# A change to a kernel

A Trainium2 kernel in raw Bass. Each change is traced through the code before it is run; then its result is given, and at the end why.

## The inputs

From the reference program:

~~~python
kernel_name = 'mk_prb_d1_jaxref_r8_bfec6f'
_drawn_inputs = setup_inputs
def setup_inputs(seed: int=0):
    np.random.seed(seed)
    _w = jnp.asarray
    def _L0_attn_setup():
        import jax, jax.numpy as jnp
        import numpy as np
        HEAD_NUM = 16
        NEG_BIG = 1000000.0
        key = jax.random.key(seed)
        ks = jax.random.split(key, 5)
        E = 128
        B, S = (1, 512)
        x = jax.random.normal(ks[0], (B, S, E), dtype=jnp.float32)
        W1 = jax.random.normal(ks[1], (E, 3 * E), dtype=jnp.float32) * (1.0 / np.sqrt(E))
        b1 = jax.random.normal(ks[2], (3 * E,), dtype=jnp.float32) * 0.02
        Wp = jax.random.normal(ks[3], (E, E), dtype=jnp.float32) * (1.0 / np.sqrt(E))
        bp = jax.random.normal(ks[4], (E,), dtype=jnp.float32) * 0.02
        return {'x': x, 'W1': W1, 'b1': b1, 'Wp': Wp, 'bp': bp}
    _L0_attn_in = _L0_attn_setup()
    def _L0_ffn_setup():
        import jax, jax.numpy as jnp
        import numpy as np
        TOP_K = 2
        def _ffn(x, gw, uw, dw):
            return jax.nn.silu(x @ gw.T) * (x @ uw.T) @ dw.T
        key = jax.random.key(seed)
        ks = jax.random.split(key, 8)
        w = lambda k, shape: jax.random.normal(k, shape, jnp.float32) * 0.02
        return dict(x=jax.random.normal(ks[0], (4, 256, 128), jnp.float32), gate_w=w(ks[1], (8, 128)), expert_gate=w(ks[2], (8, 352, 128)), expert_up=w(ks[3], (8, 352, 128)), expert_down=w(ks[4], (8, 128, 352)), shared_gate=w(ks[5], (352, 128)), shared_up=w(ks[6], (352, 128)), shared_down=w(ks[7], (128, 352)))
    _L0_ffn_in = _L0_ffn_setup()
    _d = {'L0_attn_x': _L0_attn_in['x'], 'L0_attn_W1': _L0_attn_in['W1'], 'L0_attn_b1': _L0_attn_in['b1'], 'L0_attn_Wp': _L0_attn_in['Wp'], 'L0_attn_bp': _L0_attn_in['bp'], 'L0_ffn_gate_w': _L0_ffn_in['gate_w'], 'L0_ffn_expert_gate': _L0_ffn_in['expert_gate'], 'L0_ffn_expert_up': _L0_ffn_in['expert_up'], 'L0_ffn_expert_down': _L0_ffn_in['expert_down'], 'L0_ffn_shared_gate': _L0_ffn_in['shared_gate'], 'L0_ffn_shared_up': _L0_ffn_in['shared_up'], 'L0_ffn_shared_down': _L0_ffn_in['shared_down']}
    _x0 = _d['L0_attn_x']
    _d['L0_attn_x'] = jax.random.normal(jax.random.fold_in(jax.random.key(seed), 1), (8, 512, 128), dtype=_x0.dtype)
    del _x0
    return _d
def setup_inputs(seed=0):
    import zlib
    import numpy as np
    out = dict(_drawn_inputs(seed))
    spreads = {}
    factors = {'L0_attn_b1': 17.328,
     'L0_attn_bp': 15.961,
     'L0_ffn_gate_w': 8.0,
     'L0_ffn_expert_gate': 8.0,
     'L0_ffn_expert_up': 8.0,
     'L0_ffn_expert_down': 8.0,
     'L0_ffn_shared_gate': 5.959,
     'L0_ffn_shared_up': 5.908,
     'L0_ffn_shared_down': 5.937}
    for name, (base, spread) in spreads.items():
        noise = np.random.default_rng([zlib.crc32(name.encode()), seed]).standard_normal(out[name].shape)
        drawn = base * np.exp(spread * noise) if base else spread * noise
        out[name] = jnp.asarray(drawn.astype(out[name].dtype))
    for name, factor in factors.items():
        out[name] = (out[name] * factor).astype(out[name].dtype)
    return out
~~~

## The kernel

This version passes the check below. Parts that the changes do not touch are left out, as marked.

~~~python
from contextlib import ExitStack
import concourse.bass as bass
from concourse import mybir
F32 = mybir.dt.float32
F32R = mybir.dt.float32r
BF16 = mybir.dt.bfloat16
I32 = mybir.dt.int32
U32 = mybir.dt.uint32
ALU = mybir.AluOpType
ACT = mybir.ActivationFunctionType
AX = mybir.AxisListType
P = 128
E = 128
B, S = 8, 512
T = B * S
H = 16
D = E // H
NB = S // P
NT = T // P
HG = 4
NG = H // HG
NX = 8
F = 352
FC = 3
FR = F - 2 * P
NTILE = 2 * T // P + NX
SLOTS = NTILE * P
ER = E + 1
NPAIR = NTILE // 2
PR = 2 * P
NOWHERE = 4
SCALE = float(D) ** -0.5
EPS = 1e-5
NEG = -1.0e30
NU = 11
ST_KB = [0, 0, 0, 0, 1, 1, 1, 1, 2, 2, 3]
ST_HEADS = [[0], [1], [2], [3], [0], [1], [2], [3], [0, 1], [2, 3], [0, 1, 2, 3]]
MX_QB = [0, 1, 1, 2, 2, 2, 2, 3, 3, 3, 3]
MX_HEADS = [[0, 1, 2, 3], [0, 1], [2, 3], [0], [1], [2], [3], [0], [1], [2], [3]]
UB = NG * NU
AHEAD = NU + 6
AV_UNITS = [4, 8, 10, 11]
PRIME_AO, PRIME_T, PRIME_F, PRIME_ATOUT, PRIME_A = 1, 2, 1, 1, 1
PRIME_HID, PRIME_HIDT, PRIME_Y = 1, 2, 3
def attention_moe_kernel(nc, x, w_qkv, b_qkv, w_out, b_out, gate_w, e_gu, e_down, s_gu, s_down, out):
    x_tok = x.rearrange("b s e -> (b s) e")
    out_tok = out.rearrange("b s e -> (b s) e")
    q_rows = nc.dram_tensor("q_rows", [H, 3 * D, S], F32, kind="Internal").ap()
    k_rows = nc.dram_tensor("k_rows", [H, 3 * D, S], F32, kind="Internal").ap()
    sorted_x = nc.dram_tensor("sorted_x", [SLOTS, ER], F32, kind="Internal").ap()
    y_tok = nc.dram_tensor("y_tok", [NOWHERE + 2 * T, E], F32, kind="Internal").ap()
    att_T = nc.dram_tensor("att_T", [B, E, S], F32, kind="Internal").ap()
    with ExitStack() as ctx:
        def sb(name, shape, dt=F32, stack=ctx):
            return stack.enter_context(nc.sbuf_tensor(name, shape, dt))
        def ps(name, shape, stack=ctx):
            return stack.enter_context(nc.psum_tensor(name, shape, F32))
        def sem(name):
            return ctx.enter_context(nc.semaphore(name))
# ... lines 60 to 62 left out
        before = sb("before", [P, P], BF16)
# ... lines 64 to 78 left out
        columns = sb("columns", [1, NPAIR + 2, 4], I32)
        lg = sb("lg", [P, NT, NX])
        bn = sb("bn", [P, NT, 6])
        mv = sb("mv", [P, NT, 2])
# ... lines 83 to 91 left out
        def batch_buffers(i):
            q_bd[i] = sb(f"q_bd{i}", [P, H, S], F32R, attn)
            k_st[i] = sb(f"k_st{i}", [P, NG, S], F32R, attn)
            v32[i] = sb(f"v32_{i}", [P, NB, H, 32], F32, attn)
# ... lines 96 to 127 left out
        inv_sum = sb("inv_sum", [P, NB * HG], F32, attn)
        first = ExitStack()
        x_all = sb("x_all", [P, NT, E], F32, first)
        first.close()
        probs = sb("probs", [P, NU, S], F32, attn)
        attn.close()
# ... lines 134 to 168 left out
        ffn.close()
        bank = [ps(f"bank{i}", [P, S]) for i in range(8)]
        st_bank, mx_bank, av_bank = [bank[0], bank[1], bank[4]], bank[2:4], bank[5]
        first_mx_bank = [bank[2], bank[3], bank[4]]
        row_bank, proj_bank = bank[6], bank[7]
        x_ld = [sem(f"x_ld{i}") for i in range(4)]
        ones_ld = [sem(f"ones_ld{i}") for i in range(2)]
# ... lines 176 to 182 left out
        vec_p, stat1, o_half = sem("vec_p"), sem("stat1"), sem("o_half")
        xn_done, xT_done, xnT_done = sem("xn_done"), sem("xT_done"), sem("xnT_done")
        lg_done, lg_kept = sem("lg_done"), sem("lg_kept")
        vec = sem("vec")
        z_ready, e_ready, hot_ready, count_done, counts_kept, base_ready, routed = (
# ... lines 188 to 211 left out
        def half(b, par, n):
            if isinstance(b, int):
                return (b + n) // 2
            return b[1] + (par + n) // 2
        def at(b, par):
            return b if isinstance(b, int) else 2 * b[1] + par
        def shift(t, par, d):
            if isinstance(t, int):
                return t + d, (t + d) % 2
            return ("r", t[1] + (par + d) // 2), (par + d) % 2
        def qkv_bank(b, c):
            return row_bank if isinstance(b, int) and b == 0 and c == 1 else proj_bank
        def sums_of(b, par):
            return o_last if isinstance(b, int) and b == B - 1 else o_sb[par]
        def res_bank_of(b):
            return bank[0] if isinstance(b, int) and b == B - 1 else bank[6]
        def held(engine, value):
            return value if isinstance(value, int) else engine.snap(value)
        def loads_of(t):
            return t.rearrange("(g j) r t -> j r g t", j=HG)
# ... lines 232 to 241 left out
            def constant_rows(par):
                for g in range(NG):
                    sp.dma_start(k_st[par][P - 1:P, g, :].bitcast(F32), one_row[:]).then_inc(ones_ld[par], 16)
# ... lines 245 to 262 left out
            def max_row_in(b, par, g):
                n = at(b, par)
                sp.wait_ge(m_ready, sp.snap(NG * n + g + 1))
                sp.dma_start(q_bd[par][P - 1:P, HG * g:HG * (g + 1), :].bitcast(F32), m_row[g][:].bitcast(F32)).then_inc(m_ld[g], 16)
# ... lines 267 to 296 left out
            def attention(b, par, more, more2):
                n = at(b, par)
                nxt, _ = shift(b, par, 1)
                nxt2, _ = shift(b, par, 2)
                max_row_in(b, par, NG - 1)
                if more:
                    max_row_in(nxt, 1 - par, 0)
                if more2:
                    sp.wait_ge(qk_ld[1 - par], sp.snap(16 * 2 * HG * (half(b, par, 1) + 1)))
                    split_rows_out(nxt2, par)
                if more:
                    max_row_in(nxt, 1 - par, 1)
                if more2:
                    sp.wait_ge(st_done[NU - 1], sp.snap(NG * (n + 1)))
                    split_rows_in(nxt2, par)
                elif more:
                    expert_weights()
                if more:
                    max_row_in(nxt, 1 - par, 2)
                dst = sp.snap(n * E) if not isinstance(n, int) else n * E
                sp.wait_ge(aT_ready, sp.snap(n + 1 + PRIME_ATOUT))
                sp.dma_start(att_T.rearrange("b e s -> (b e) s")[bass.ds(dst, E), :], a_T[:]).then_inc(aT_st, 16)
# ... lines 319 to 324 left out
            def pair_rows(t, n):
                start = sp.snap(n * PR) if not isinstance(n, int) else n * PR
                return t[bass.ds(start, PR), :].rearrange("(k p) e -> p k e", p=P)
# ... lines 328 to 331 left out
            def expert_pair(t, par):
                n = at(t, par)
                sp.wait_ge(xg_tr, sp.snap(n + 1))
                sp.wait_ge(y_rows_kept, sp.snap(n + 1))
                sp.dma_start(xg[par][:], pair_rows(sorted_x, n + 2)).then_inc(xg_ld[par], 16)
# ... lines 337 to 339 left out
            def attention_in(b, par):
                n = at(b, par)
                src = n * E if isinstance(n, int) else sp.snap(n * E)
                sp.dma_start(a_in[par][:], att_T.rearrange("b e s -> (b e) s")[bass.ds(src, E), :]).then_inc(a_ld[par], 16)
            def residual_in(b, par):
                n = at(b, par)
                tok = n * S if isinstance(n, int) else sp.snap(n * S)
                sp.dma_start(x_in[par][:], x_tok[bass.ds(tok, S), :].rearrange("(n p) e -> p n e", p=P)).then_inc(r_ld[par], 16)
# ... lines 348 to 353 left out
            def last_out(b, par):
                n = at(b, par)
                tok = n * S if isinstance(n, int) else sp.snap(n * S)
                sp.wait_ge(o_sum, sp.snap(n + 1))
                sp.dma_start(out_tok[bass.ds(tok, S), :].rearrange("(n p) e -> p n e", p=P), sums_of(b, par)[:]).then_inc(o_st[par], 16)
# ... lines 359 to 378 left out
        def _(pool):
# ... lines 380 to 409 left out
            def link(ins):
                chain[0] += 1
                ins.then_inc(vec_r, 1)
                pool.wait_ge(vec_r, chain[0])
            def over_experts(out, t, op):
                link(pool.tensor_tensor(four[:], t[:, :, 0:4], t[:, :, 4:8], op))
                link(pool.tensor_tensor(two[:], four[:, :, 0:2], four[:, :, 2:4], op))
                link(pool.tensor_tensor(out, two[:, :, 0], two[:, :, 1], op))
            def mask_block(n, g, kb):
                first = ([0] + AV_UNITS)[kb]
                for u in range(first, AV_UNITS[kb]):
                    pool.wait_ge(exp_done[u], n * NG + g + 1)
                heads = len(ST_HEADS[first])
                w = S - kb * P
                diag = probs[:, first:AV_UNITS[kb], 0:heads * w].rearrange("p u (h w) -> p u h w", h=heads)[:, :, :, 0:P]
                pool.affine_select(out=diag, in_=diag, compare_op=ALU.is_ge, fill=0.0, base=0,
                                   pattern=[[0, HG // heads], [0, heads], [1, P]], channel_multiplier=-1).then_inc(masked[kb], 1)
            for kb in range(NB):
                mask_block(0, 0, kb)
            def sum_rows():
                pool.wait_ge(base_ready, 1)
                link(pool.tensor_tensor(slot[:], counts[:, 0], base_row[:, None, :].broadcast_to(each), ALU.add))
                link(pool.tensor_tensor(slot[:], slot[:], upto[:], ALU.add))
                link(pool.tensor_tensor(slot[:], slot[:], counts[:, 1], ALU.subtract))
            def choose_rows(c):
                link(pool.tensor_tensor(hot[c][:], hot[c][:], slot[:], ALU.mult))
                over_experts(slot_f[:, c, :], hot[c], ALU.add)
            def keep_slots():
                pool.tensor_copy(slot_idx[:], slot_f[:]).then_inc(routed, 1)
                pool.wait_ge(routed, 1)
                pool.wait_ge(fill_done, 32)
            def number_rows(c):
                pool.iota(xn_rows[:, :, E:ER], pattern=[[P, NT], [0, 1]], base=NOWHERE + c * T, channel_multiplier=1,
                          allow_small_or_imprecise_dtypes=True).then_inc(rows_numbered, 1)
                pool.wait_ge(rows_numbered, c + 1)
# ... lines 445 to 471 left out
                (wout_hi[:], wout_lo[:], wout[:]), (sdn_hi[:, 0:2], sdn_lo[:, 0:2], sdn[:, 0:2]),
                (sdn_hi[0:FR, 2], sdn_lo[0:FR, 2], sdn[0:FR, 2])]
            every = NPAIR // (len(splits) + 1)
            for t in range(NPAIR):
                pool.wait_ge(y_rows_kept, t + 1)
                pool.wait_ge(y_out, t + 1 + PRIME_Y)
                for k in range(2):
                    pool.indirect_dma_start(y_tok, bass.IndirectOffsetOnAxis(ap=y_rows[:, t, k:k + 1], axis=0),
                                            y_sb[t % 2][:, k, :], None).then_inc(y_st[t % 2], 16)
                if t == 0:
                    pool.wait_ge(f_done, B + PRIME_F)
                    pool.wait_ge(aT_st, 16 * (B + 1))
                    pool.wait_ge(w_late, 16 * 5)
                if t % every == 0 and t // every < len(splits):
                    hi, lo, whole = splits[t // every]
                    pool.tensor_copy(hi, whole).then_inc(shared_high, 1)
                    pool.wait_ge(shared_high, t // every + 1)
                    pool.tensor_tensor(lo, whole, hi.bitcast(F32), ALU.subtract).then_inc(shared_split, 1)
            def low_parts(b, par):
                n = at(b, par)
                for c in range(FC):
                    m = min(P, F - c * P)
                    pool.wait_ge(shid_high, FC * n + c + 1)
                    pool.tensor_tensor(s_hid_lo[par][0:m, c, :], s_hid[0:m, c, :], s_hid_hi[par][0:m, c, :].bitcast(F32),
                                       ALU.subtract).then_inc(shid_split, 1)
                pool.wait_ge(a_high, n + 1)
                pool.tensor_tensor(a_lo[par][:], a_in[par][:], a_hi[par][:].bitcast(F32), ALU.subtract).then_inc(a_split, 1)
            with pool.Fori(0, B // 2) as i:
                for par in range(2):
                    low_parts(("r", i), par)
        @block.tensor
        def _(pe):
            def project(n, c, done):
                pe.matmul(qkv_bank(n, c)[:], wqkv[:, c, :], xnT[:, bass.ds(n * S, S)], start=True, stop=True).then_inc(done, 1)
            def v_transposes(n):
                pe.wait_ge(v_biased, n + 1)
                for k in range(NB):
                    ins = pe.transpose(proj_bank[:, k * P:(k + 1) * P], vT[:, k * P:(k + 1) * P], ident[:])
                ins.then_inc(v_tr, 1)
            def max_unit(par, g, u, dst):
                qb, heads = MX_QB[u], MX_HEADS[u]
                w = (qb + 1) * P
                for i, j in enumerate(heads):
                    pe.matmul(dst[:, i * w:(i + 1) * w], q_bd[par][0:P - 1, HG * g + j, qb * P:(qb + 1) * P],
                              k_st[par][0:P - 1, g, 0:w], start=(i == 0), stop=False, skip_group_check=True)
                nh = len(heads)
                diag = dst[:, 0:nh * w].rearrange("p (h w) -> p h w", h=nh)[:, :, qb * P:w]
                pe.matmul(diag, ident_bf[:], mask_qk[:, 0:nh, :], start=False, stop=True, skip_group_check=True).then_inc(mx_done[u], 1)
            def max_transposes(g, groups):
                pe.wait_ge(red_done[NU - 1], groups)
                pe.transpose(row_bank[0:HG * NB, 0:P], neg_max[:, g].rearrange("p h n -> p (h n)"), ident[:]).then_inc(m_tr, 1)
            def score_unit(par, g, u, dst):
                kb, heads = ST_KB[u], ST_HEADS[u]
                w = S - kb * P
                nh = len(heads)
                h0 = HG * g + heads[0]
                pe.matmul(dst[:, 0:nh * w], k_st[par][:, g, kb * P:(kb + 1) * P], q_bd[par][:, h0:h0 + nh, kb * P:S],
                          start=True, stop=True).then_inc(st_done[u], 1)
            def value_bundle(par, g, kb, groups):
                pe.wait_ge(masked[kb], groups)
                for j in range(HG):
                    u, lo = [(j, 0), (4 + j, 0), (8 + j // 2, j % 2 * 2 * P), (10, j * P)][kb]
                    w = S - kb * P
                    ins = pe.matmul(av_bank[32 * j:32 * j + 32, kb * P:S], v32[par][:, kb, HG * g + j, :], probs[:, u, lo:lo + w],
                                    start=(kb == 0), stop=(kb == NB - 1), skip_group_check=True)
                ins.then_inc(av_done[kb], 1)
            def to_tokens(g):
                for k in range(NB):
                    ins = pe.transpose(row_bank[:, k * P:(k + 1) * P], av_sb[g % 2][:, k * P:(k + 1) * P], ident[:])
                ins.then_inc(t_done, 1)
            def to_features():
                for k in range(NB):
                    ins = pe.transpose(row_bank[:, k * P:(k + 1) * P], a_tok[:, k, :], ident[:])
                ins.then_inc(f_done, 1)
            def x_transposes(b):
                pe.wait_ge(xn_done, b + 1)
                if b >= 2:
                    pe.wait_ge(xnT_done, b - 1)
                for n in range(NB):
                    ins = pe.transpose(bank[b % 2][:, n * P:(n + 1) * P], xn_rows[:, b * NB + n, 0:E], ident[:])
                ins.then_inc(xT_done, 1)
            def router_block(n):
                ins = pe.matmul(lg_bank[:, n * NX:(n + 1) * NX], xnT[:, n * P:(n + 1) * P], gate[:],
                                start=(n == 0), stop=True, skip_group_check=True)
                if n == NT - 1:
                    ins.then_inc(lg_done, 1)
            def router(b):
                pe.wait_ge(xnT_done, b + 1)
                for n in range(b * NB, (b + 1) * NB):
                    router_block(n)
            def first_project(n, c):
                if n:
                    pe.wait_ge(qk_split, 2 * n + c)
                pe.wait_ge(xnT_done, n + 1)
                project(n, c, v_proj if c == 2 else qk_proj)
            lg_bank = bank[5]
            pe.wait_ge(consts, 1)
            pe.wait_ge(w_early, 48)
            x_transposes(0)
            first_project(0, 0)
            first_project(0, 1)
            x_transposes(1)
            x_transposes(2)
            x_transposes(3)
            for b in range(3):
                router(b)
            x_transposes(4)
            router(3)
            x_transposes(5)
            router(4)
            router(5)
            x_transposes(6)
            x_transposes(7)
            def count_tokens():
                pe.wait_ge(hot_ready, 1)
                pe.wait_ge(qk_split, 2 * 3)
                n = NT * NX
                chosen = hot_bf[:].rearrange("p n x -> p (n x)")
                pe.matmul(proj_bank[:, 0:n], before[:], chosen, start=True, stop=True, skip_group_check=True)
                pe.matmul(proj_bank[:, n:2 * n], ones_bf[:], chosen, start=False, stop=True, skip_group_check=True).then_inc(count_done, 1)
            pe.wait_ge(consts, 3)
            pe.wait_ge(qk_ld[0], 16 * 2 * HG)
            pe.wait_ge(ones_ld[0], 16 * NG)
            pe.wait_ge(xnT_done, B)
            def first_max_unit(v):
                g, u = divmod(v, NU)
                if v >= 3:
                    pe.wait_ge(red_done[(v - 3) % NU], (v - 3) // NU + 1)
                max_unit(0, g, u, first_mx_bank[v % 3])
                first = 6 * NB
                for n in range(first + v * (NT - first) // AHEAD, first + (v + 1) * (NT - first) // AHEAD):
                    if v < AHEAD:
                        router_block(n)
            for v in range(NU):
                first_max_unit(v)
            max_transposes(0, 1)
            for v in range(NU, AHEAD):
                first_max_unit(v)
            first_project(1, 0)
            pe.wait_ge(m_ld[0], 16)
            for u in range(NU):
                if u >= 2:
                    pe.wait_ge(exp_done[u - 2], 1)
                score_unit(0, 0, u, st_bank[(u + 1) % 2])
                for v in range(AHEAD + 3 * u, min(AHEAD + 3 * u + 3, UB)):
                    first_max_unit(v)
                if u == 3:
                    pe.wait_ge(m_ready, 1)
                    max_transposes(1, 2)
                if u == 0:
                    first_project(1, 1)
                if u == 3:
                    pe.wait_ge(qk_split, 4)
                    project(0, 2, v_proj)
                if u == 5:
                    v_transposes(0)
                if u == 7:
                    pe.wait_ge(m_ready, 2)
                    max_transposes(2, 3)
                if u == 8:
                    pe.wait_ge(v_ready, 1)
                    pe.wait_ge(lg_kept, 1)
                    value_bundle(0, 0, 0, 1)
            pe.wait_ge(m_ready, 3)
            pe.wait_ge(red_done[8], NG)
            pe.wait_ge(ones_ld[1], 16 * NG)
            g_bank, u_bank = bank[0:2], bank[2:4]
            xgT_bank, hidT_bank, y_bank = bank[4], bank[5:7], bank[7]
            def load_columns(step):
                clamped = "DVE clamps the expert before it multiplies"
                _, cols = nc.values_load_multi_w_load_instructions(
                    columns[0:1, bass.ds(step, 1), :].rearrange("o s c -> o (s c)"), engines=[mybir.EngineType.PE], min_val=0,
                    max_val=(NX - 1) * 2 * F, skip_runtime_bounds_check_because=clamped)
                return [c if k < 2 else nc.s_assert_within(c, 0, (NX - 1) * FC * E, skip_runtime_bounds_check_because=clamped)
                        for k, c in enumerate(cols)]
            def x_step(t, par):
                n = at(t, par)
                pe.wait_ge(xg_ld[par], 16 * (half(t, par, 0) + 1))
                for k in range(2):
                    ins = pe.transpose(xgT_bank[:, k * P:(k + 1) * P], xg[par][:, k, 0:E], ident[:])
                ins.then_inc(xg_tr, 1)
            def gate_up(par, cols, step):
                pe.wait_ge(xg_split, step)
                hi, lo = (w[:].rearrange("p x a f -> p (x a f)") for w in (egu_hi, egu_lo))
                for k in range(2):
                    g, u = g_bank[k][:, 0:F], u_bank[k][:, 0:F]
                    gate_cols, up_cols = bass.ds(cols[k], F), bass.ds(cols[k] + F, F)
                    pe.matmul(g, xgT_hi[par][:, k, :], hi[:, gate_cols], start=True, stop=False)
                    pe.matmul(g, xgT_hi[par][:, k, :], lo[:, gate_cols], start=False, stop=False)
                    pe.matmul(u, xgT_hi[par][:, k, :], hi[:, up_cols], start=True, stop=False)
                    pe.matmul(u, xgT_hi[par][:, k, :], lo[:, up_cols], start=False, stop=False)
                    pe.matmul(g, xgT_lo[par][:, k, :], hi[:, gate_cols], start=False, stop=True)
                    pe.matmul(u, xgT_lo[par][:, k, :], hi[:, up_cols], start=False, stop=True).then_inc(gu_done, 1)
            def down(par, cols, step):
                pe.wait_ge(hidT_done, step)
                pe.wait_ge(y_out, step)
                w = edn[:].rearrange("p x c e -> p (x c e)")
                for k in range(2):
                    for c in range(FC):
                        m = min(P, F - c * P)
                        ins = pe.matmul(y_bank[:, k * E:(k + 1) * E], hidT[par][0:m, c, k, :], w[0:m, bass.ds(cols[2 + k] + c * E, E)],
                                        start=(c == 0), stop=(c == FC - 1))
                ins.then_inc(y_done, 1)
            def hid_transposes(step):
                pe.wait_ge(hid_done, step)
                for k in range(2):
                    for c in range(FC):
                        m = min(P, F - c * P)
                        col = (c % 2 * 2 + k) * P
                        ins = pe.transpose(hidT_bank[c // 2][0:m, col:col + P], hid[:, k, c * P:c * P + m], ident[:])
                ins.then_inc(hid_tr, 1)
            def after_gate_up(t, par, has_next, has_t, has_1):
                n = at(t, par)
                step = held(pe, n + 2)
                if has_next or has_1:
                    cols = load_columns(n + 1)
                if has_next:
                    x_step(*shift(t, par, 1))
                if has_1:
                    down(1 - par, cols, step)
                if has_t:
                    hid_transposes(step)
                if has_next:
                    gate_up(1 - par, cols, step)
            def attention(b, par, more, more2):
                n = at(b, par)
                for k in range(NG):
                    g = (k + 1) % NG
                    spar = par if g else 1 - par
                    finished, scored = held(pe, n * NG + k + 1), held(pe, n * NG + k + 2)
                    before_max, with_max = held(pe, (n + 1) * NG + k), held(pe, (n + 1) * NG + k + 1)
                    for u in range(NU):
                        s = k * NU + u
                        if g or more:
                            if u == 0:
                                pe.wait_ge(m_ld[g], 16 * (n + 1 if g else n + 2))
                                if g == 0:
                                    pe.wait_ge(v_ready, n + 2)
                            if not more:
                                if s == 0:
                                    pe.wait_ge(red_done[NU - 1], B * NG)
                                if s < 4:
                                    pe.wait_ge(exp_done[NU - 1], finished)
                                else:
                                    pe.wait_ge(exp_done[(s - 4) % NU], n * NG + (s - 4) // NU + 2)
                                score_unit(spar, g, u, bank[s % 4])
                            else:
                                if u >= 3:
                                    pe.wait_ge(exp_done[u - 3], scored)
                                else:
                                    pe.wait_ge(exp_done[(9, 10, 8)[u]], finished)
                                score_unit(spar, g, u, st_bank[u % 3])
                        if more:
                            if s == 0:
                                pe.wait_ge(qk_ld[1 - par], 16 * 2 * HG * (half(b, par, 1) + 1))
                            if u >= 2:
                                pe.wait_ge(red_done[u - 2], with_max)
# ... lines 729 to 762 left out
                            if isinstance(n, int) and n == 1:
                                pe.wait_ge(counts_kept, 1)
                            project(n + 1, 2, v_proj)
                        if more and s == 8:
                            v_transposes(n + 1)
                        if more2 and s == 13:
                            pe.wait_ge(v_ready, n + 2)
                            project(n + 2, 0, qk_proj)
                        if more2 and s == 19:
                            pe.wait_ge(qk_split, 2 * (n + 2) + 1)
                            project(n + 2, 1, qk_proj)
            for b in range(2):
                attention(b, b, True, True)
            with pe.Fori(1, B // 2 - 1) as i:
                for par in range(2):
                    attention(("r", i), par, True, True)
            attention(B - 2, 0, True, False)
            attention(B - 1, 1, False, False)
            pe.wait_ge(aT_ready, B + PRIME_ATOUT)
            pe.wait_ge(edn_ld, 16 * FC)
            pe.wait_ge(w_late, 16 * 5)
            after_gate_up(0, 0, True, True, False)
            after_gate_up(1, 1, True, True, True)
            with pe.Fori(1, NPAIR // 2 - 1) as i:
                for par in range(2):
                    after_gate_up(("r", i), par, True, True, True)
            tok_bank = bank[7]
            def shared_up(t, par, chunks=range(FC)):
                n = at(t, par)
                for c in chunks:
                    m = min(P, F - c * P)
                    if not (isinstance(n, int) and n == 0):
                        pe.wait_ge(shid_done, FC * (n - 1) + c + 1)
                    tok = bass.ds(n * S, S)
                    for a in range(2):
                        dst, cols = bank[2 * c + a][0:m, :], slice(c * P, c * P + m)
                        pe.matmul(dst, sgu_hi[:, a, cols], xn_hi[:, tok], start=True, stop=False)
                        pe.matmul(dst, sgu_hi[:, a, cols], xn_lo[:, tok], start=False, stop=False)
                        ins = pe.matmul(dst, sgu_lo[:, a, cols], xn_hi[:, tok], start=False, stop=True)
                    ins.then_inc(sgu_done, 1)
            def shared_down(t, par):
                n = at(t, par)
                res_bank = res_bank_of(t)
                if not (isinstance(n, int) and n in (0, B - 1)):
                    pe.wait_ge(res_out, n)
                rows = [slice(0, min(P, F - c * P)) for c in range(FC)]
                for c, r in enumerate(rows):
                    pe.wait_ge(shid_high, FC * n + c + 1)
                    pe.matmul(res_bank[:], sdn_hi[r, c, :], s_hid_hi[par][r, c, :], start=(c == 0), stop=False)
                    pe.matmul(res_bank[:], sdn_lo[r, c, :], s_hid_hi[par][r, c, :], start=False, stop=False)
                pe.wait_ge(a_high, n + 1)
                pe.matmul(res_bank[:], wout_hi[:], a_hi[par][:], start=False, stop=False)
                pe.matmul(res_bank[:], wout_lo[:], a_hi[par][:], start=False, stop=False)
                for c, r in enumerate(rows):
                    pe.wait_ge(shid_split, FC * n + c + 1)
                    pe.matmul(res_bank[:], sdn_hi[r, c, :], s_hid_lo[par][r, c, :], start=False, stop=False)
                pe.wait_ge(a_split, n + 1)
                pe.matmul(res_bank[:], wout_hi[:], a_lo[par][:], start=False, stop=True).then_inc(res_done, 1)
            def back_to_tokens(t, par):
                n = at(t, par)
                pe.wait_ge(res_out, n + 1)
                if not (isinstance(n, int) and n == 0):
                    pe.wait_ge(o_sum, n)
                for k in range(NB):
                    ins = pe.transpose(tok_bank[:, k * P:(k + 1) * P], resT[:, k * P:(k + 1) * P], ident[:])
                ins.then_inc(o_tr, 1)
            for t in range(NPAIR - 2, NPAIR):
                after_gate_up(t, t % 2, t + 1 < NPAIR, True, True)
            pe.wait_ge(shared_split, B + 5)
            shared_up(0, 0, range(2))
            after_gate_up(NPAIR, NPAIR % 2, False, False, True)
            shared_up(0, 0, range(2, FC))
            shared_up(1, 1)
            shared_down(0, 0)
            with pe.Fori(1, B // 2) as i:
                for par in range(2):
                    shared_up(("r", i), par)
                    back_to_tokens(*shift(("r", i), par, -2))
                    shared_down(*shift(("r", i), par, -1))
            shared_down(B - 1, 1)
            back_to_tokens(B - 2, 0)
            back_to_tokens(B - 1, 1)
        @block.scalar
        def _(act):
            def split_high(n, c):
                dst, wr = ((q_hi, q_wr), (k_hi, k_wr))[c]
                act.wait_ge(qk_proj, 2 * n + c + 1)
                if not (isinstance(n, int) and n == 0):
                    act.wait_ge(wr, 48 * n)
                act.activation(dst[:], qkv_bank(n, c)[:], ACT.Identity, bias=bqkv[:, c:c + 1]).then_inc(qk_hi, 1)
            def first_std(i):
                act.wait_ge(stats, i + 1)
                q = slice(i * NT // 4, (i + 1) * NT // 4)
                act.activation(std[:, q], var[:, q], ACT.Sqrt).then_inc(std_done, 1)
            def xT_out(b):
                act.wait_ge(xT_done, b + 1)
                act.activation(xnT[:, b * S:(b + 1) * S], bank[b % 2][:], ACT.Copy).then_inc(xnT_done, 1)
            act.wait_ge(w_early, 48)
            first_std(0)
            xT_out(0)
            first_std(1)
            split_high(0, 0)
            split_high(0, 1)
            xT_out(1)
            first_std(2)
            for b in range(2, 5):
                xT_out(b)
            first_std(3)
            for b in range(5, 8):
                xT_out(b)
            act.wait_ge(lg_done, 1)
            act.activation(lg[:].rearrange("p n x -> p (n x)"), bank[5][:, 0:NT * NX], ACT.Copy).then_inc(lg_kept, 1)
            split_high(1, 0)
            split_high(1, 1)
            def exp_unit(g, u, groups, groups_before, src):
                w = (S - ST_KB[u] * P) * len(ST_HEADS[u])
                act.wait_ge(st_done[u], groups)
                if u in (0, 4, 8, 10) and groups_before is not None:
                    act.wait_ge(av_done[(0, 4, 8, 10).index(u)], groups_before)
                act.activation(probs[:, u, 0:w], src[:, 0:w], ACT.Exp, scale=SCALE).then_inc(exp_done[u], 1)
            g_bank, xgT_bank, y_bank = bank[0:2], bank[4], bank[7]
            def x_out(t, par):
                n = at(t, par)
                act.wait_ge(xg_tr, n + 1)
                if not (isinstance(n, int) and n < 2):
                    act.wait_ge(gu_done, 2 * n - 2)
                act.activation(xgT_hi[par][:].rearrange("p k m -> p (k m)"), xgT_bank[:, 0:PR], ACT.Copy).then_inc(xgT_done, 1)
            def attention(b, par, more, more2):
                n = at(b, par)
                for k in range(NG):
                    g = (k + 1) % NG
                    finished, scored = held(act, n * NG + k + 1), held(act, n * NG + k + 2)
                    for u in range(NU):
                        if g or more:
                            exp_unit(g, u, scored, finished, st_bank[u % 3] if more else bank[(k * NU + u) % 4])
                        if not more and k == NG - 1 and u == 0:
                            x_out(0, 0)
                        if u == (4 if more else 3):
                            for kb in range(NB):
                                act.wait_ge(av_done[kb], finished)
                            act.wait_ge(t_done, finished)
                            act.activation(av_sb[k % 2][:], av_bank[:], ACT.Copy).then_inc(av_out, 1)
                        s = k * NU + u
                        if isinstance(n, int) and n == 0 and s == 7:
                            act.wait_ge(z_ready, 1)
                            act.activation(prob[:], logit[:], ACT.Exp).then_inc(e_ready, 1)
                        if isinstance(n, int) and n == 0 and s == 40:
                            act.wait_ge(count_done, 1)
                            act.activation(counts[:].rearrange("p a n x -> p (a n x)"), proj_bank[:], ACT.Copy).then_inc(counts_kept, 1)
                        if more2 and s == 14:
                            split_high(n + 2, 0)
                        if more2 and s == 20:
                            split_high(n + 2, 1)
            for u in range(NU):
                exp_unit(0, u, 1, None, st_bank[(u + 1) % 2])
            for b in range(2):
                attention(b, b, True, True)
            with act.Fori(1, B // 2 - 1) as i:
                for par in range(2):
                    attention(("r", i), par, True, True)
            attention(B - 2, 0, True, False)
            attention(B - 1, 1, False, False)
            def sigmoid_part(t, par):
                n = at(t, par)
                for k in range(2):
                    act.wait_ge(gu_done, 2 * n + k + 1)
                    act.wait_ge(hid_done, n + PRIME_HID)
                    act.activation(sg[:, k, :], g_bank[k][:, 0:F], ACT.Silu).then_inc(sg_done, 1)
            def result(t, par):
                n = at(t, par)
                act.wait_ge(y_done, n + 1)
                if not (isinstance(n, int) and n < 2):
                    act.wait_ge(y_st[par], 16 * 2 * half(t, par, 0))
                act.activation(y_sb[par][:].rearrange("p k e -> p (k e)"), y_bank[:, 0:2 * E], ACT.Copy).then_inc(y_out, 1)
            def expert_step(t, par, has_t, has_next, has_1):
                if has_t:
                    sigmoid_part(t, par)
                if has_next:
                    x_out(*shift(t, par, 1))
                if has_1:
                    result(*shift(t, par, -1))
            expert_step(0, 0, True, True, False)
            expert_step(1, 1, True, True, True)
            with act.Fori(1, NPAIR // 2 - 1) as i:
                for par in range(2):
                    expert_step(("r", i), par, True, True, True)
            for t in range(NPAIR - 2, NPAIR + 1):
                expert_step(t, t % 2, t < NPAIR, t + 1 < NPAIR, True)
            def shared_sigmoid(n, c):
                m = min(P, F - c * P)
                act.wait_ge(sgu_done, FC * n + c + 1)
                if not (isinstance(n, int) and n == 0):
                    act.wait_ge(shid_done, FC * (n - 1) + c + 1)
                act.activation(s_sig[0:m, c, :], bank[2 * c][0:m, :], ACT.Silu).then_inc(ssig_done, 1)
            def hidden_high(n, par, c):
                m = min(P, F - c * P)
                act.wait_ge(shid_done, FC * n + c + 1)
                if c == 0 and not (isinstance(n, int) and n < 2):
                    act.wait_ge(res_done, n - 1)
                act.activation(s_hid_hi[par][0:m, c, :], s_hid[0:m, c, :], ACT.Copy).then_inc(shid_high, 1)
            def shared_step(t, par):
                n = at(t, par)
                shared_sigmoid(n, 0)
                for c in range(1, FC):
                    shared_sigmoid(n, c)
                    hidden_high(n, par, c - 1)
                hidden_high(n, par, FC - 1)
                act.wait_ge(a_ld[par], 16 * (half(t, par, 0) + 1))
                act.activation(a_hi[par][:], a_in[par][:], ACT.Copy).then_inc(a_high, 1)
            def result_out(t, par):
                n = at(t, par)
                act.wait_ge(res_done, n + 1)
                if not (isinstance(n, int) and n == 0):
                    act.wait_ge(o_tr, n)
                act.activation(resT[:], res_bank_of(t)[:], ACT.Identity, bias=bout[:, 0:1]).then_inc(res_out, 1)
            shared_step(0, 0)
            with act.Fori(0, B // 2 - 1) as i:
                for par in range(2):
                    shared_step(*shift(("r", i), par, 1))
                    result_out(("r", i), par)
            shared_step(B - 1, 1)
            result_out(B - 2, 0)
            result_out(B - 1, 1)
        @block.vector
        def _(dve):
            chain = [0]
            def link(ins):
                chain[0] += 1
                ins.then_inc(vec, 1)
                dve.wait_ge(vec, chain[0])
            dve.memset(one_row[:], 1.0).then_inc(ones_set, 1)
            link(dve.memset(columns[:], 0))
            for i, (s_, n_) in enumerate(((av_out, PRIME_AO), (t_done, PRIME_T), (f_done, PRIME_F), (aT_ready, PRIME_ATOUT), (aT_st, 16), (a_done, PRIME_A),
                                            (hid_done, PRIME_HID), (hidT_done, PRIME_HIDT), (y_out, PRIME_Y))):
                dve.memset(primed[:, i:i + 1], 0.0).then_inc(s_, n_)
            QT = NT // 4
            def block_stats(i):
                dve.wait_ge(x_ld[i], 16)
                for n in range(i * QT, (i + 1) * QT):
                    ins = dve.bn_stats(bn[:, n, :], x_all[:, n, :])
                ins.then_inc(stat1, 1)
            def variance(i):
                q = slice(i * QT, (i + 1) * QT)
                dve.wait_ge(stat1, i + 1)
                for n in range(i * QT, (i + 1) * QT):
                    ins = dve.bn_aggr(mv[:, n, :], bn[:, n, :])
                link(ins)
                dve.tensor_scalar(var[:, q], mv[:, q, 1], EPS, None, ALU.add).then_inc(stats, 1)
            def normal_scale(i):
                q = slice(i * QT, (i + 1) * QT)
                dve.wait_ge(std_done, i + 1)
                link(dve.reciprocal(rstd[:, q], std[:, q]))
                link(dve.scalar_tensor_tensor(out=newton[:, q], in0=rstd[:, q], scalar=-0.5, in1=rstd[:, q], op0=ALU.mult, op1=ALU.mult))
                link(dve.tensor_tensor(newton[:, q], newton[:, q], var[:, q], ALU.mult))
                link(dve.scalar_tensor_tensor(out=rstd[:, q], in0=newton[:, q], scalar=1.5, in1=rstd[:, q], op0=ALU.add, op1=ALU.mult))
            def normal_rows(b):
                for n in range(b * NB, (b + 1) * NB):
                    ins = dve.tensor_scalar(xn_rows[:, n, 0:E], x_all[:, n, :], mv[:, n, 0:1], rstd[:, n:n + 1], ALU.subtract, ALU.mult)
                ins.then_inc(xn_done, 1)
            def split_low(n, c):
                hi, lo, wr = ((q_hi, q_lo, q_wr), (k_hi, k_lo, k_wr))[c]
                dve.wait_ge(qk_hi, 2 * n + c + 1)
                if not (isinstance(n, int) and n == 0):
                    dve.wait_ge(wr, 48 * n)
                dve.scalar_tensor_tensor(out=lo[:], in0=qkv_bank(n, c)[:], scalar=bqkv[:, c:c + 1], in1=hi[:].bitcast(F32),
                                         op0=ALU.add, op1=ALU.subtract).then_inc(qk_split, 1)
            def value_bias(n):
                dve.wait_ge(v_proj, n + 1)
                if not (isinstance(n, int) and n == 0):
                    dve.wait_ge(v_tr, n)
                dve.tensor_scalar(vT[:], proj_bank[:], bqkv[:, 2:3], None, ALU.add).then_inc(v_biased, 1)
# ... lines 1034 to 1063 left out
            def route_exponents():
                dve.wait_ge(lg_kept, 1)
                link(dve.tensor_reduce(pick[:], lg[:], AX.X, ALU.max))
                dve.tensor_tensor(logit[:], lg[:], pick[:, :, None].broadcast_to(each), ALU.subtract).then_inc(z_ready, 1)
            def route_probabilities():
                dve.wait_ge(e_ready, 1)
                link(dve.tensor_reduce(pick[:], prob[:], AX.X, ALU.add))
                link(dve.reciprocal(pick[:], pick[:]))
                link(dve.tensor_tensor(prob[:], prob[:], pick[:, :, None].broadcast_to(each), ALU.mult))
            def route_best(c):
                if c == 1:
                    link(dve.scalar_tensor_tensor(out=prob[:], in0=hot[0][:], scalar=-4.0, in1=prob[:], op0=ALU.mult, op1=ALU.add))
                link(dve.tensor_reduce(best[c][:], prob[:], AX.X, ALU.max))
                link(dve.tensor_tensor(cand[:], prob[:], best[c][:, :, None].broadcast_to(each), ALU.is_equal))
# ... lines 1078 to 1083 left out
            def route_chosen():
                dve.tensor_tensor(hot_bf[:], hot[0][:], hot[1][:], ALU.add).then_inc(hot_ready, 1)
            def route_weights():
                link(dve.scalar_tensor_tensor(out=pick[:], in0=best[0][:], scalar=1e-20, in1=best[1][:], op0=ALU.add, op1=ALU.add))
                link(dve.reciprocal(pick[:], pick[:]))
                for c in range(2):
                    link(dve.tensor_tensor(topw[:, c, :], best[c][:], pick[:], ALU.mult))
            def route_blocks():
                dve.wait_ge(counts_kept, 1)
                for x in range(NX):
                    ins = dve.tensor_tensor_scan(upto[:, :, x], ones_f[:], counts[:, 1, :, x], 0.0, ALU.mult, ALU.add)
                link(ins)
# ... lines 1096 to 1115 left out
            def max_rows(n, g):
                dve.wait_ge(m_tr, n * NG + g + 1)
                if not (isinstance(n, int) and n == 0):
                    dve.wait_ge(m_ld[g], 16 * n)
                dve.tensor_copy(m_row[g][:], row_bank[0:HG * NB, 0:P]).then_inc(m_ready, 1)
# ... lines 1121 to 1131 left out
            for u in range(UB):
                reduce_unit(u // NU, u % NU, first_mx_bank[u % 3], u // NU + 1)
                if u == NU - 1:
                    max_rows(0, 0)
                if u == AHEAD - 1:
                    split_low(1, 0)
                if u == AHEAD + 2:
                    split_low(1, 1)
                if u == AHEAD + 12:
                    max_rows(0, 1)
                    value_bias(0)
                if u == AHEAD + 18:
                    value_rows(0, 0)
            max_rows(0, 2)
            def x_low(t, par):
                n = at(t, par)
                dve.wait_ge(xgT_done, n + 1)
                dve.tensor_tensor(xgT_lo[par][:].rearrange("p k m -> p (k m)"), bank[4][:, 0:PR],
                                  xgT_hi[par][:].bitcast(F32).rearrange("p k m -> p (k m)"), ALU.subtract).then_inc(xg_split, 1)
            def result_rows(t, par):
                n = at(t, par)
                dve.wait_ge(xg_ld[par], 16 * (half(t, par, 0) + 1))
                dve.tensor_tensor(y_rows[:, bass.ds(n, 1), :].rearrange("p o k -> p (o k)"), xg[par][:, :, E], nowhere[:, par], ALU.max).then_inc(y_rows_kept, 1)
# ... lines 1155 to 1160 left out
            def attention(b, par, more, more2):
                n = at(b, par)
                for k in range(NG):
                    with_max = held(dve, (n + 1) * NG + k + 1)
                    for u in range(NU):
                        s = k * NU + u
                        if more:
                            reduce_unit(k, u, mx_bank[s % 2], with_max)
                        if u == 4 and k == 0:
                            max_rows(n, NG - 1)
                        if u == 4 and k and more:
                            max_rows(n + 1, k - 1)
                        if u == 0 and not more and k == NG - 1:
                            x_low(0, 0)
                            result_rows(0, 0)
                        if u == 7:
                            normalise(n, k)
                        if u == 7 and not more and k < NG - 1:
                            for x in range(3 * k, min(3 * k + 3, NX)):
                                split_weights(x)
                        if isinstance(n, int) and n == 0:
                            if s == 2:
                                route_exponents()
                            if s == 10:
                                route_probabilities()
                            if s in (12, 20):
                                route_best(s // 20)
                            if s in (17, 23):
                                route_choice(s // 20)
                            if s == 27:
                                route_chosen()
                            if s == 31:
                                route_weights()
                        if isinstance(n, int) and n == 1:
                            if s == 2:
                                route_blocks()
                            if s == 10:
                                route_rows()
                            if s == 17:
                                route_tiles()
                        if more and s == 5:
                            value_bias(n + 1)
                        if more and s == 9:
                            value_rows(n + 1, 1 - par)
                        if more2 and s == 15:
                            split_low(n + 2, 0)
                        if more2 and s == 21:
                            split_low(n + 2, 1)
                        if u == 10 and k == NG - 1:
                            dve.wait_ge(f_done, n + 1 + PRIME_F)
                            dve.wait_ge(aT_st, 16 * (n + 1))
                            dve.tensor_copy(a_T[:], row_bank[:]).then_inc(aT_ready, 1)
# ... lines 1213 to 1218 left out
            attention(B - 1, 1, False, False)
            u_bank, hidT_bank = bank[2:4], bank[5:7]
            def hidden(t, par):
                n = at(t, par)
# ... lines 1223 to 1235 left out
            def expert_step(t, par, has_next):
                hidden(t, par)
                if has_next:
                    x_low(*shift(t, par, 1))
                hiddenT_out(t, par)
                if has_next:
                    result_rows(*shift(t, par, 1))
# ... lines 1243 to 1249 left out
            def shared_hidden(t, par):
                n = at(t, par)
                for c in range(FC):
                    m = min(P, F - c * P)
                    dve.wait_ge(ssig_done, FC * n + c + 1)
                    if not (isinstance(n, int) and n == 0):
                        dve.wait_ge(shid_split, FC * (n - 1) + c + 1)
                    dve.tensor_tensor(s_hid[0:m, c, :], s_sig[0:m, c, :], bank[2 * c + 1][0:m, :], ALU.mult).then_inc(shid_done, 1)
            def add_choices(t, par):
                n = at(t, par)
# ... lines 1260 to 1271 left out
            def add_rest(t, par):
                n = at(t, par)
                dve.wait_ge(o_half, 2 * n + 2)
                dve.wait_ge(o_tr, n + 1)
                dve.tensor_tensor(sums_of(t, par)[:], sums_of(t, par)[:], bank[7][:].rearrange("p (n e) -> p n e", e=E), ALU.add).then_inc(o_sum, 1)
            shared_hidden(0, 0)
            shared_hidden(1, 1)
# ... lines 1279 to 1287 left out
_OUTS = [((B, S, E), "float32")]
def kernel(L0_attn_x, L0_attn_W1, L0_attn_b1, L0_attn_Wp, L0_attn_bp, L0_ffn_gate_w, L0_ffn_expert_gate,
# ... lines 1290 to 1305 left out
    for name, a in laid_out.items():
        a = np.ascontiguousarray(a)
        arrays[f"in_{name}"] = a
        args[name] = nc.dram_tensor(f"in_{name}", a.shape, mybir.dt.from_np(a.dtype), kind="ExternalInput").ap()
    (shape, dtype), = _OUTS
    out = nc.dram_tensor("out_0", shape, mybir.dt.from_np(np.dtype(dtype)), kind="ExternalOutput").ap()
# ... lines 1312 to 1315 left out
~~~

## The check

Each version is built for the chip and then run in the instruction-level simulator with its race detector on. The run must end, and the outputs must be finite and agree with the reference within bounds. A version can fail by a data race, a semaphore race, a deadlock, NaN or inf, wrong values, a read of memory that it has not written, or a refusal by the build. The simulator fills memory that was never written with NaN and refuses most reads of bytes that still belong to an earlier tile.

## Change 1, to the kernel above

~~~diff
--- before.py
+++ after.py
@@ -579,7 +579,6 @@
             router(3)
             x_transposes(5)
             router(4)
-            router(5)
             x_transposes(6)
             x_transposes(7)
             def count_tokens():
@@ -592,16 +591,11 @@
             pe.wait_ge(consts, 3)
             pe.wait_ge(qk_ld[0], 16 * 2 * HG)
             pe.wait_ge(ones_ld[0], 16 * NG)
-            pe.wait_ge(xnT_done, B)
             def first_max_unit(v):
                 g, u = divmod(v, NU)
                 if v >= 3:
                     pe.wait_ge(red_done[(v - 3) % NU], (v - 3) // NU + 1)
                 max_unit(0, g, u, first_mx_bank[v % 3])
-                first = 6 * NB
-                for n in range(first + v * (NT - first) // AHEAD, first + (v + 1) * (NT - first) // AHEAD):
-                    if v < AHEAD:
-                        router_block(n)
             for v in range(NU):
                 first_max_unit(v)
             max_transposes(0, 1)
@@ -615,6 +609,10 @@
                 score_unit(0, 0, u, st_bank[(u + 1) % 2])
                 for v in range(AHEAD + 3 * u, min(AHEAD + 3 * u + 3, UB)):
                     first_max_unit(v)
+                if 1 <= u < 7:
+                    pe.wait_ge(xnT_done, B)
+                    for n in range(5 * NB + 2 * (u - 1), 5 * NB + 2 * u):
+                        router_block(n)
                 if u == 3:
                     pe.wait_ge(m_ready, 1)
                     max_transposes(1, 2)
@@ -870,8 +868,6 @@
             first_std(3)
             for b in range(5, 8):
                 xT_out(b)
-            act.wait_ge(lg_done, 1)
-            act.activation(lg[:].rearrange("p n x -> p (n x)"), bank[5][:, 0:NT * NX], ACT.Copy).then_inc(lg_kept, 1)
             split_high(1, 0)
             split_high(1, 1)
             def exp_unit(g, u, groups, groups_before, src):
@@ -915,6 +911,9 @@
                             split_high(n + 2, 1)
             for u in range(NU):
                 exp_unit(0, u, 1, None, st_bank[(u + 1) % 2])
+                if u == 6:
+                    act.wait_ge(lg_done, 1)
+                    act.activation(lg[:].rearrange("p n x -> p (n x)"), bank[5][:, 0:NT * NX], ACT.Copy).then_inc(lg_kept, 1)
             for b in range(2):
                 attention(b, b, True, True)
             with act.Fori(1, B // 2 - 1) as i:
~~~

### Trace

1. The hunks in order.
   - PE preamble: `router(5)` goes (blocks 20 to 23, bank[5], with its wait `xnT_done >= 6`).
   - PE before the max units: `pe.wait_ge(xnT_done, B)` goes, and `first_max_unit` loses its router blocks 24 to 31 (bank[5]).
   - PE score loop: for u = 1 to 6, after the score and max units, a wait `xnT_done >= 8` and two router blocks are added.
   - ACT preamble: the wait on `lg_done` and the copy bank[5] to `lg` (`lg_kept`) go.
   - ACT first exp loop: the same wait and copy come after `exp_unit` u = 6.

2. Router coverage. NT = 32, NB = 4. `router(0)` to `router(4)` give blocks 0 to 19. The new range gives u = 1: 20, 21; u = 3: 24, 25; u = 6: 30, 31. Each of the 32 blocks is written once, and n = 31 raises `lg_done`. Only n = 0 has `start=True`; it clears the bank's written-bits, and later blocks write disjoint columns whose bits are clear, so they overwrite. No other printed PE write reaches bank[5] before u = 8. Coverage and values hold.

3. Does the accumulator bank[5] get reused too early? `value_bundle(0, 0, 0, 1)` at u = 8 follows `pe.wait_ge(lg_kept, 1)`, and ACT raises that with the copy itself. Its `start=True` matmuls therefore write the bank only after the read. The ACT operand forms are those of the old copy, PSUM to SBUF in fp32. This closes.

4. Can the moved copy deadlock? ACT at u = 6 waits `lg_done`, which PE raises after `score_unit` 6 and max units v = 35 to 37. Those need reductions up to 34. DVE, on the way there, stops after reduction 29 for `m_tr >= 2` and `v_proj >= 1`.
   - PE issues both at u = 3, after `m_ready >= 1` and `qk_split >= 4`.
   - `qk_split` 4 is `split_low(1, 1)` after reduction 19. It needs `qk_hi` 4, hence ACT `split_high(1, 1)`, hence `first_project(1, 1)` at PE u = 0.
   - PE u = 8 first needs `exp_done[6]`, which ACT raises before its `lg_done` wait.

   ACT reaches its exponentials without that wait now, so nothing it had to deliver is held behind the router. The printed lines show no cycle. DVE `route_exponents` comes later, in attention batch 0 at s = 2, and still waits `lg_kept`.

5. Is `xnT` read before it is written? Blocks 20 to 31 read columns 2560 to 4095, written by `xT_out(5)` to `xT_out(7)`. The new wait `xnT_done >= 8` precedes the first block. `router(4)` waits 5 for blocks 16 to 19, `first_project(1, 0)` and `first_project(1, 1)` wait 2. Every reader of the feature rows is covered.

6. The removed wait `xnT_done >= B` had another possible role. `x_transposes(b)` writes `bank[b % 2]`, and `xT_out(b)` on ACT reads it:
   `act.activation(xnT[:, b * S:(b + 1) * S], bank[b % 2][:], ACT.Copy).then_inc(xnT_done, 1)`.
   For b = 7, PE waits `xnT_done >= 6` and then writes bank[1]; for b = 6 it waits 5 and writes bank[0]. The last reads, `xT_out(6)` of bank[0] and `xT_out(7)` of bank[1], raise the semaphore to 7 and 8. Who waits for 8 before those banks are written again? The max units use bank[2], bank[3], bank[4]. The scores use `st_bank[(u + 1) % 2]`: u = 0 writes bank[1], u = 1 writes bank[0].

7. Bank[1], u = 0. Before `score_unit(0, 0, 0, ...)` the PE waits are `consts`, `qk_ld[0]`, `ones_ld[0]`, `red_done` for units up to 13, `red_done[10] >= 1`, `qk_split >= 2` and `xnT_done >= 2` in `first_project(1, 0)`, then `m_ld[0] >= 16`. The u = 0 score has no `exp_done` wait. The new `xnT_done` wait sits behind `1 <= u`, so it comes later. Could one of the others imply `xT_out(7)`?
   - `qk_split` 2 follows `split_high(0, 1)`, which ACT runs before `xT_out(1)`.
   - `m_ld[0]` follows SP's wait on `m_ready` 1, from `max_rows(0, 0)` after reduction 10. That waits `m_tr` 1, a PE transpose gated by a DVE reduction.
   - DVE's first printed need for ACT work beyond `xT_out(7)` is `split_low(1, 0)`, waiting `qk_hi >= 3`, and it sits after reduction 16. PE has asked for reductions only up to 13.

   Parts of `reduce_unit`, `split_rows_out` and `split_rows_in` are left out; no printed line there supplies the order. So ACT's read of bank[1] and PE's new write of bank[1] are unordered.

8. Bank[0], u = 1. After the u = 0 score, `first_project(1, 1)` waits `qk_split >= 3`. That value comes from `split_low(1, 0)`, which waits `qk_hi >= 3`, which ACT raises in `split_high(1, 0)` behind `xT_out(7)`. ACT is strict FIFO per the Trainium skill's TensorE page, so this orders bank[0] before `score_unit` 1. A chain closes bank[0] but arrives one score unit too late for bank[1].

9. Does the `probs` overlay on `x_all` lose anything? ACT's first exponential follows `st_done[0]` from PE, which already waited `xn_done >= 8` in `x_transposes(7)`, so DVE's reads of `x_all` are finished. That placement holds.

10. Does time hide the bank[1] case? In practice 17 max units and their reductions lie between the transpose and the score, so ACT probably finishes its copy and the values may be right. The Trainium skill's PSUM page asks for a semaphore guard per bank and quadrant, since nothing arbitrates an overlap. Elapsed time is no ordering, and the check runs a race detector.

11. Weighing. Coverage, flags, deadlock and `lg` hand-over all close. The one fault left is the write of bank[1] by the first score unit against the read by `xT_out(7)`, formerly ordered by the removed wait. It exists on every schedule as a missing order. The forecast is a data race on PSUM; the remaining doubt is an edge in the left-out SP or DVE lines.

Verdict before the run: it fails with a data race (chance of passing: 14 in 100).

### Result

The version failed with a data race.

~~~text
PsumBankConflict: PSUM bank conflict (core 0): PE WRITE(bank1) and the earlier Activation READ(bank1) both use PSUM bank 1, partitions 0-31, and nothing orders them: the earlier instruction is Activation instruction #14 and engine PE is only synchronized with Activation instructions through #12.
Prior Instruction I-7833 : ACT Activation wait:S[xT_done]>=8 out=[dt.float32@xnT_set+3584:[[4096, 128], [1, 512]]] in=[dt.float32@bank1_set:[[512, 128], [1, 512]], 0, 1, 0] func=ActivationFunctionType.Copy  update:S[xnT_done]++1
Current Instruction I-1961 :  PE Matmult wait:S[m_ld0]>=16 out=[dt.float32@bank1_set:[[512, 128], [1, 512]]] in=[dt.float32r@q_bd0_set:[[8192, 128], [1, 512]], dt.float32r@k_st0_set:[[2048, 128], [1, 128]]] start_tensor_calc=True stop_tensor_calc=True tile_size=(128, 128) tile_position=(0, 0)  update:S[st_done0]++1
~~~

## Trying a fix

Step 7 found this: Activation #14 is `xT_out(7)` reading bank 1, PE's write is `score_unit` 0 (`st_done0`), and #12 is `xT_out(5)`, covered by `x_transposes(7)`. The moved `xnT_done >= B` wait must precede the score loop.

~~~diff
--- before.py
+++ after.py
@@ -603,4 +603,5 @@
                 first_max_unit(v)
             first_project(1, 0)
+            pe.wait_ge(xnT_done, B)
             pe.wait_ge(m_ld[0], 16)
             for u in range(NU):
@@ -611,5 +612,4 @@
                     first_max_unit(v)
                 if 1 <= u < 7:
-                    pe.wait_ge(xnT_done, B)
                     for n in range(5 * NB + 2 * (u - 1), 5 * NB + 2 * u):
                         router_block(n)
~~~

PE now waits for all eight `xT_out` copies before its first score, so bank 1 is ordered, bank 0 too, and router blocks 20 to 31 keep their `xnT` guard. ACT needs only `xT_done` 8 and early DVE statistics for that, all issued earlier, so no cycle arises. The moved router blocks and `lg` copy still stay outside the max units. Remaining doubt is an order lost in left-out lines that the stop at bank 1 hid. Chance of passing: 91 in 100.

The patched version passed the check.

The pass confirms that the moved wait orders bank 1 before the first score; the patched version was not run on a chip. The patch cures the fault and gives up a first score that may start before `xT_out(7)` ends. One phrase of the forecast is false: "ACT needs only `xT_done` 8 and early DVE statistics". `split_high(0, 0)` and `split_high(0, 1)` also wait `qk_proj` 1 and 2, and `w_early` is awaited first. PE and the loads supply these earlier, so no cycle follows.

## Why change 1 failed

The Trainium skill's PSUM page gives the rule: two engines on one bank and quadrant need an order, reads included. Before the change, `pe.wait_ge(xnT_done, B)` ahead of the max units gave it. By that page a chip does not arbitrate: an overlap raises `PSUM_COLLISION`, and the ACT read may return wrong data. Whether the two meet in time on a chip was not tried.

The trace in hindsight. The forecast before the first run was right, and by the true cause. Step 7 decided it, and step 6 supplied the banks and the values 5, 6, 7 and 8.

Step 10 is false in "17 max units and their reductions lie between". PE issues 17 max units, v = 0 to 16, but `red_done[(v - 3) % NU]` makes it wait only through reduction 13, so 14 reductions are forced before the score. Step 7 had this number right.

Step 4 is too broad in "nothing it had to deliver is held behind the router": `exp_unit` 7 to 10 follow the `lg_done` wait on ACT. PE raises `lg_done` at u = 6 after waiting for no exponential past `exp_done[4]`, so no cycle follows.

Step 8's bank[0] chain stands: `qk_split` >= 3 leads to `split_high(1, 0)`, behind `xT_out(7)`.

Step 7 left open an order through the left-out `reduce_unit`, `split_rows_out` and `split_rows_in`. The message settles that none exists. The patched version supports steps 2 to 5 on coverage, deadlock and the `lg` copy, in the simulator only.

To carry over. When a semaphore wait is moved later together with the reads it seems to serve, list every buffer, and every PSUM bank and quadrant, that the awaited engine was still reading or writing, and check that each conflicting access by the waiting engine between the old and new places of the wait is ordered in another way, including the first trip of a loop whose new wait is skipped at u = 0.
